# A change to a kernel

A Trainium2 kernel in raw Bass for eight cores. Each change is traced through the code before it is run; then its result is given, and at the end why.

## The inputs

The reference program's inputs, by name, type and shape, before any split over the cores:

~~~text
L0_attn_x: float32 [8, 256, 256]
L0_attn_wq: float32 [256, 2048]
L0_attn_wk: float32 [256, 2048]
L0_attn_wv: float32 [256, 2048]
L0_attn_conv_q: float32 [4, 2048]
L0_attn_conv_k: float32 [4, 2048]
L0_attn_conv_v: float32 [4, 2048]
L0_attn_wfa: float32 [256, 128]
L0_attn_wfb: float32 [128, 16]
L0_attn_wb: float32 [256, 16]
L0_attn_wga: float32 [256, 128]
L0_attn_wgb: float32 [128, 2048]
L0_attn_a_log: float32 [16]
L0_attn_dt_bias: float32 [16]
L0_attn_o_norm_w: float32 [128]
L0_attn_wo: float32 [2048, 256]
L0_attn_ln1_w: float32 [256]
L0_attn_ln2_w: float32 [256]
L0_attn_w_gate: float32 [256, 1024]
L0_attn_w_up: float32 [256, 1024]
L0_attn_w_down: float32 [1024, 256]
L0_ffn_router_w: float32 [256, 8]
L0_ffn_Wa: float32 [8, 256, 128]
L0_ffn_Wb: float32 [8, 128, 256]
~~~

## The kernel

This version passes the check below. Parts that the changes do not touch are left out, as marked.

~~~python
from contextlib import ExitStack
import concourse.bass as bass
from concourse import mybir
F32 = mybir.dt.float32
F32R = mybir.dt.float32r
U32 = mybir.dt.uint32
ALU = mybir.AluOpType
ACT = mybir.ActivationFunctionType
AX = mybir.AxisListType
LOG_EXP = "natural_log_exp_and_others"
SILU = "silu_and_others"
CORES = 8
P = 128
T, D = 256, 256
KT = D // P
TT_ = T // P
H, DH = 16, 128
TAPS = 4
NE, RANK = 8, 128
PAIRS = NE // 2
LOW, INNER = 128, 1024
NM = INNER // P
GM = 3
PER = 2
UNITS = H // PER
CH = PER * TT_
N = CH * P
WSLOTS = 4
OSLOTS = 2
SUB = 32
SUBS = P // SUB
BATCH = 2
BATCHES = UNITS // BATCH
POOL_SUMS = 6
INVERT_STEPS = (6, 10, 10)
SHARE = (0, 0, 9, 11)
ROUND_STEPS = ((2, 7, 0, 0), (0, 3, 2, 2), (0, 1, 3, 0))
FAR_BATCH = 2
PIECES = 8
PIECE = KT * INNER // PIECES
BLOCKS = BATCH * CH * SUBS
SETS = P // BLOCKS
WIDE = SUB // SETS
YSLOTS = 4
EPS = 1e-6
LN_EPS = 1e-5
FAR = -30720.0
def wait(eng, sem, value):
    if value > 0:
        eng.wait_ge(sem, value)
def spread(ap, shape, axis=2):
    return ap.unsqueeze(axis).to_broadcast(shape)
class Semaphores:
    def __init__(self, nc, ctx):
        self.nc, self.all = nc, {}
        ctx.callback(self.release)
    def __call__(self, name):
        if name not in self.all:
            self.all[name] = self.nc.alloc_semaphore(name=name)
        return self.all[name]
    def release(self):
        self.nc.clear_and_free_semaphores(list(self.all.values()))
        self.nc.all_engine_barrier()
class Tiles:
    pass
class Steps:
    def __init__(self, sem):
        self.sem, self.count = sem, 0
    def next(self):
        self.count += 1
        return self.sem, 1
    def wait(self, eng):
        eng.wait_ge(self.sem, self.count)
def three_products(nc, out, left, right, halves, first=True, last=True, right_low=None, **more):
    passes = [(a, b, k) for a, b in ((0, 0), (1, 0), (0, 1)) for k in range(halves)]
    for i, (a, b, k) in enumerate(passes):
        if right_low and (b, k) == (1, 0):
            nc.tensor.wait_ge(*right_low)
        done = nc.tensor.matmul(out, left(a, k), right(b, k), start=(first and i == 0),
                                stop=(last and i == len(passes) - 1), **more)
    return done
def by_chunk(x):
    return x.rearrange("p (c i) -> p c i", c=CH)
def half(ap, second):
    return ap.rearrange("p (b c) i -> p b c i", c=TT_)[:, :, second, :]
def by_tile(bank):
    return bank[:].rearrange("p (t d) -> p t d", t=TT_)
def allocate(nc, ctx):
    def sb(name, shape, dt=F32):
        place[name] = -(-nc.sbuf_base // 32) * 32
        return ctx.enter_context(nc.sbuf_tensor(name, shape, dt))
    def rounded(name, room, at, shape):
        return nc.alloc_sbuf_tensor_at(name, shape, F32R, offset=place[room] + 4 * at)[:]
    place = {}
    g = Tiles()
    g.f_stats = sb("f_stats", [P, TT_, 6])
    g.f_mv = sb("f_mv", [P, TT_, 2])
    g.a_stats = sb("a_stats", [P, TT_, 6])
    g.a_mv = sb("a_mv", [P, TT_, 2])
    g.lnv = sb("lnv", [P, TT_])
    g.rstd = sb("rstd", [P, TT_])
    g.q1 = sb("q1", [P, TT_])
    g.q2 = sb("q2", [P, TT_])
    g.q3 = sb("q3", [P, TT_])
    g.lnq = sb("lnq", [P, TT_])
    g.rn = sb("rn", [P, TT_])
    g.total = sb("total", [P, TT_])
    g.rtotal = sb("rtotal", [P, TT_])
    g.lnv2 = sb("lnv2", [P, TT_])
    g.rstd2 = sb("rstd2", [P, TT_])
    g.lnr = sb("lnr", [P, TT_])
    g.both = sb("both", [P, TT_])
    g.ms = sb("ms", [P, TT_])
    g.lnm = sb("lnm", [P, TT_])
    g.rms2 = sb("rms2", [P, TT_])
    g.logits = sb("logits", [P, TT_, NE])
    g.top = sb("top", [P, TT_, NE])
    g.topf = sb("topf", [P, TT_, NE])
    g.diff = sb("diff", [P, TT_, NE])
    g.diff2 = sb("diff2", [P, TT_, NE])
    g.ex = sb("ex", [P, TT_, NE])
    g.hit0 = sb("hit0", [P, TT_, NE])
    g.hit1 = sb("hit1", [P, TT_, NE])
    g.hits = sb("hits", [P, TT_, NE])
    g.chosen = sb("chosen", [P, TT_, NE])
    g.comb = sb("comb", [P, TT_, NE])
    g.z = sb("z", [P, TT_, H])
    g.zb = sb("zb", [P, TT_, H])
    g.az = sb("az", [P, TT_, H])
    g.ez = sb("ez", [P, TT_, H])
    g.lz = sb("lz", [P, TT_, H])
    g.ezb = sb("ezb", [P, TT_, H])
    g.softplus = sb("softplus", [P, TT_, H])
    g.decay = sb("decay", [P, H, TT_])
    g.ezb1 = sb("ezb1", [P, TT_, H])
    g.ssq = sb("u_ssq", [P, UNITS * CH])
    g.k2 = sb("u_k2", [P, UNITS * CH])
    g.q2sum = sb("u_q2sum", [P, UNITS * CH])
    g.rk = sb("u_rk", [P, UNITS * CH])
# ... lines 140 to 150 left out
    g.after = sb("after", [P, P])
# ... lines 152 to 182 left out
    g.xn = sb("xn", [P, TT_, D])
    g.xnT = sb("xnT", [P, KT, T])
# ... lines 185 to 203 left out
    g.Lb = [x.rearrange("p (j i) -> p j i", j=SUB) for x in
            (blocks[:, 0:SUB * SUB], blocks[:, SUB * SUB:], room[:, 0:SUB * SUB])]
    g.Yb = sb("Yb", [P, BATCHES, WIDE, SUB])
    g.outer = [sb(f"outer{i}", [P, SUB * WIDE // 2]) for i in range(2)]
    g.Y = [sb(f"Y{i}", [P, CH, P]) for i in range(YSLOTS)]
    g.flat = [sb(f"flat{i}", [P, SUBS, SUB]) for i in range(YSLOTS)]
# ... lines 210 to 214 left out
    g.St = sb("St", [P, PER, DH])
    g.QS = sb("QS", [P, CH, DH])
    g.O = by_chunk(g.conv[2][:])
    g.OG = g.xnT[:].rearrange("p k t -> p (k t)")
    g.og_parts = [rounded("og_hi", "experts_or_gates", 0, [P, UNITS, N]), rounded("og_lo", "Pt", 0, [P, UNITS, N])]
    g.wo_hi = rounded("wo_hi", "qT", 0, [P, UNITS, PER, D])
# ... lines 221 to 225 left out
    g.act_lo = [rounded(f"act_lo{i}", "vT", (2 + i) * N, [P, N]) for i in range(2)]
    g.h_parts = [rounded(f"h2_{part}", room, 0, [P, KT, T]) for part, room in (("hi", "hT"), ("lo", "xnT"))]
    size, low = KT * INNER, "projections_or_mlp"
    g.gate_parts = [rounded("gate_hi", "Lb", 0, [P, KT, INNER]), rounded("gate_lo", low, 0, [P, KT, INNER])]
# ... lines 230 to 234 left out
    g.first_hidden = [x[:] for x in (g.hc[0], g.hc[1], g.conv[0], g.conv[1])]
    g.xn_parts = [rounded(f"xnT_{part}", "qT", i * N, [P, KT, T]) for i, part in enumerate(("hi", "lo"))]
    g.hidden = [[rounded(f"hidden{p}_hi", "qT", (2 + p) * N, [P, N]),
                 rounded(f"hidden{p}_lo", "vT", (UNITS // 2 + p) * N, [P, N])] for p in range(PAIRS)]
    g.bank = [ctx.enter_context(nc.psum_tensor(f"bank{i}", [P, N], F32)) for i in range(8)]
    return g
def ffn_load(sp, g, S, d):
    for e in range(0, NE, 2):
        for k in range(KT):
            sp.dma_start(g.wa[:, k, e:e + 2], d["Wa"][e:e + 2, k * P:(k + 1) * P, :].rearrange("e p r -> p e r")
                         ).then_inc(S(f"experts_in{e}"), 16)
        sp.dma_start(g.wb[:, e:e + 2], d["Wb"][e:e + 2].rearrange("e r d -> r e d")).then_inc(S(f"experts_in{e}"), 16)
def first_up_load(sp, g, S, d):
    for e in range(0, NE, 2):
        for k in range(KT):
            sp.dma_start(g.wa[:, k, e:e + 2], d["Wa"][e:e + 2, k * P:(k + 1) * P, :].rearrange("e p r -> p e r")
                         ).then_inc(S(f"experts_in{e}"), 16)
def first_down_load(act, g, S, d):
    for e in range(0, NE, 2):
        act.dma_start(g.wb[:, e:e + 2], d["Wb"][e:e + 2].rearrange("e r d -> r e d")
                      ).then_inc(S(f"first_down_in{e}"), 16)
def stats_vector(nc, dve, g, S, n, x, who, stats, mv):
    for t in range(TT_):
        last = nc.vector.bn_stats(stats[:, t, :], x[:, t, :])
    last.then_inc(*g.v.next())
    g.v.wait(dve)
    nc.vector.memset(g.fence[:, 0:1], 0.0)
    for t in range(TT_):
        last = nc.vector.bn_aggr(mv[:, t, :], stats[:, t, :])
    last.then_inc(S(who + "_mv"), 1)
def expert_parts(g, p, second):
    if second:
        return g.wb[:, 2 * p:2 * p + 2], [x[:, 2 * p:2 * p + 2] for x in g.wb_parts]
    return g.wa[:, :, 2 * p:2 * p + 2], [x[:, :, 2 * p:2 * p + 2] for x in g.wa_parts]
DOWN_BANKS = (3, 4)
XT_BANKS = (0, 6)
def down_bank(g, n, e):
    return g.bank[4 + e % DOWN_BANKS[n]]
def norm_vector(nc, dve, g, S, n, x):
    stats_vector(nc, dve, g, S, n, x, "f", g.f_stats, g.f_mv)
    dve.wait_ge(S("rstd"), n + 1)
    for t in range(TT_):
        nc.vector.tensor_scalar(g.xn[:, t, :], x[:, t, :], g.f_mv[:, t, 0:1], g.rstd[:, t:t + 1], ALU.subtract,
                                ALU.mult).then_inc(S("xn"), 1)
    nc.vector.tensor_tensor(g.q1[:], g.f_mv[:, :, 1], g.rstd[:], ALU.mult).then_inc(*g.v.next())
    g.v.wait(dve)
    nc.vector.tensor_tensor(g.q2[:], g.q1[:], g.rstd[:], ALU.mult).then_inc(*g.v.next())
    g.v.wait(dve)
    nc.vector.tensor_scalar(g.q3[:], g.q2[:], float(D), 1e-24, ALU.mult, ALU.max).then_inc(S("q3"), 1)
def router_vector(nc, dve, g, S, n):
    dve.wait_ge(S("router"), n + 1)
    nc.vector.tensor_copy(g.logits[:], g.bank[1][:, 0:TT_ * NE].rearrange("p (t e) -> p t e", t=TT_)
                          ).then_inc(*g.v.next())
    g.v.wait(dve)
    nc.vector.memset(g.fence[:, 1:2], 0.0)
    for t in range(TT_):
        last = nc.vector.max(g.top[:, t, :], g.logits[:, t, :])
    last.then_inc(*g.v.next())
    g.v.wait(dve)
    nc.vector.tensor_tensor(g.diff[:], g.logits[:], g.top[:, :, 0:1].to_broadcast([P, TT_, NE]), ALU.subtract
                            ).then_inc(*g.v.next())
    for t in range(TT_):
        last = nc.vector.max_index(g.topi[:, t, :], g.top[:, t, :], g.logits[:, t, :])
    last.then_inc(*g.v.next())
    g.v.wait(dve)
    dve.wait_ge(S("rn"), n + 1)
    nc.vector.tensor_tensor(g.diff2[:], g.diff[:], spread(g.rn[:, :], [P, TT_, NE]), ALU.mult
                            ).then_inc(S("diff2"), 1)
    g.v.wait(dve)
    nc.vector.tensor_copy(g.topf[:], g.topi[:]).then_inc(*g.v.next())
    g.v.wait(dve)
    dve.wait_ge(S("iota"), 1)
    names = spread(g.iota[:, :], [P, TT_, NE], 1)
    nc.vector.tensor_tensor(g.hit0[:], names, g.topf[:, :, 0:1].to_broadcast([P, TT_, NE]), ALU.is_equal)
    nc.vector.tensor_tensor(g.hit1[:], names, g.topf[:, :, 1:2].to_broadcast([P, TT_, NE]), ALU.is_equal
                            ).then_inc(*g.v.next())
    g.v.wait(dve)
    nc.vector.tensor_tensor(g.hits[:], g.hit0[:], g.hit1[:], ALU.add).then_inc(*g.v.next())
    g.v.wait(dve)
    dve.wait_ge(S("ex"), n + 1)
    nc.vector.tensor_tensor(g.chosen[:], g.ex[:], g.hits[:], ALU.mult).then_inc(*g.v.next())
    g.v.wait(dve)
    nc.vector.tensor_reduce(g.total[:], g.chosen[:], AX.X, ALU.add).then_inc(*g.v.next())
    g.v.wait(dve)
    nc.vector.reciprocal(g.rtotal[:], g.total[:]).then_inc(*g.v.next())
    g.v.wait(dve)
    nc.vector.scalar_tensor_tensor(out=g.comb[:], in0=g.chosen[:], scalar=0.5,
                                   in1=spread(g.rtotal[:, :], [P, TT_, NE]), op0=ALU.mult, op1=ALU.mult
                                   ).then_inc(*g.v.next())
    g.v.wait(dve)
def weigh(nc, dve, g, S, n, e, x, out):
    dve.wait_ge(S("down"), n * NE + e + 1)
    for t in range(TT_):
        if e > 0:
            dve.wait_ge(S("weighed"), (n * NE + e - 1) * TT_ + t + 1)
        nc.vector.scalar_tensor_tensor(
            out=out[:, t, :], in0=down_bank(g, n, e)[:, t * D:(t + 1) * D], scalar=g.comb[:, t, e:e + 1],
            in1=(x if e == 0 else out)[:, t, :], op0=ALU.mult, op1=ALU.add).then_inc(S("weighed"), 1)
def first_vector(nc, dve, g, S):
    norm_vector(nc, dve, g, S, 0, g.x)
    dve.wait_ge(S("xT"), 2)
    nc.vector.tensor_copy(g.xnT[:, 1, :], g.bank[XT_BANKS[1]][:, 0:T]).then_inc(S("xnT"), 1)
    router_vector(nc, dve, g, S, 0)
    for e in range(NE):
        weigh(nc, dve, g, S, 0, e, g.x, g.x1)
        if e == NE // 2:
            taps_vector(nc, dve, g, S)
def second_vector(nc, dve, g, S):
    norm_vector(nc, dve, g, S, 1, g.x2)
    dve.wait_ge(S("xn_hi"), 2)
    nc.vector.tensor_tensor(g.xn_parts[1], g.bank[0][:].rearrange("p (k t) -> p k t", k=KT),
                            g.xn_parts[0].bitcast(F32), ALU.subtract).then_inc(S("xn_lo"), 1)
    nc.vector.tensor_copy(g.xnT[:], g.bank[0][:].rearrange("p (k t) -> p k t", k=KT)).then_inc(S("xnT"), 1)
    router_vector(nc, dve, g, S, 1)
    for e in range(NE):
        weigh(nc, dve, g, S, 1, e, g.x2, g.x1)
def taps_vector(nc, dve, g, S):
    dve.wait_ge(S("conv_T"), 1)
    for c in range(3):
        last = nc.vector.tensor_copy(g.taps[:, c * TAPS:(c + 1) * TAPS, :],
                                     g.bank[7][:, c * TAPS * H:(c + 1) * TAPS * H].rearrange("p (t h) -> p t h", t=TAPS))
    last.then_inc(S("taps_T"), 1)
def norm_scalar(nc, act, g, S, n):
    act.wait_ge(S("f_mv"), n + 1)
    nc.scalar.activation(g.lnv[:], g.f_mv[:, :, 1], ACT.Ln, bias=LN_EPS).then_inc(*g.a.next())
    g.a.wait(act)
    nc.scalar.activation(g.rstd[:], g.lnv[:], ACT.Exp, scale=-0.5).then_inc(S("rstd"), 1)
def length_scalar(nc, act, g, S, n):
    act.wait_ge(S("q3"), n + 1)
    nc.scalar.activation(g.lnq[:], g.q3[:], ACT.Ln, scale=float(2 ** 40)).then_inc(*g.a.next())
    g.a.wait(act)
    nc.scalar.activation(g.rn[:], g.lnq[:], ACT.Exp, scale=-0.5, bias=13.862943611198906).then_inc(S("rn"), 1)
def router_scalar(nc, act, g, S, n):
    act.wait_ge(S("diff2"), n + 1)
    nc.scalar.activation(g.ex[:], g.diff2[:], ACT.Exp).then_inc(S("ex"), 1)
def first_scalar(nc, act, g, S):
    def hidden(p):
        act.wait_ge(S("up"), p + 1)
        nc.scalar.activation(g.first_hidden[p], g.bank[2 + p % 2][:], ACT.Copy).then_inc(S("hc"), 1)
    norm_scalar(nc, act, g, S, 0)
    act.wait_ge(S("xT"), 1)
    nc.scalar.activation(g.xnT[:, 0, :], g.bank[XT_BANKS[0]][:, 0:T], ACT.Copy).then_inc(S("xn_hi"), 1)
    length_scalar(nc, act, g, S, 0)
    hidden(0)
    router_scalar(nc, act, g, S, 0)
    for p in range(1, PAIRS):
        hidden(p)
# ... lines 382 to 386 left out
    def hidden(p):
        act.wait_ge(S("up"), PAIRS + p + 1)
        wait(act, S("hc_lo"), p - 1)
        nc.scalar.activation(g.hc[p % 2][:], g.bank[2 + p % 2][:], ACT.Copy)
        nc.scalar.activation(g.hidden[p][0], g.bank[2 + p % 2][:], ACT.Copy).then_inc(S("hc"), 1)
# ... lines 392 to 395 left out
def router_tensor(nc, pe, g, S):
    pe.wait_ge(S("router_in"), 16)
    for t in range(TT_):
        for k in range(KT):
            last = nc.tensor.matmul(g.bank[1][:, t * NE:(t + 1) * NE], g.xnT[:, k, t * P:(t + 1) * P],
                                    g.router[:, k, :], start=(k == 0), stop=(k == KT - 1))
    last.then_inc(S("router"), 1)
def first_tensor(nc, pe, g, S):
    for k in range(KT):
        for t in range(TT_):
            pe.wait_ge(S("xn"), t + 1)
            last = nc.tensor.transpose(g.bank[XT_BANKS[k]][:, t * P:(t + 1) * P], g.xn[:, t, k * P:(k + 1) * P],
                                       g.ident[:])
        last.then_inc(S("xT"), 1)
    warm(nc, g, 2)
    def up(p):
        pe.wait_ge(S(f"experts_in{2 * p}"), 16 * KT)
        wait(pe, S("hc"), p - 1)
        for i in range(2):
            for k in range(KT):
                if p == i == 0:
                    pe.wait_ge(S(("xn_hi", "xnT")[k]), 1)
                last = nc.tensor.matmul(g.bank[2 + p % 2][:, i * T:(i + 1) * T], g.wa[:, k, 2 * p + i, :],
                                        g.xnT[:, k, :], start=(k == 0), stop=(k == KT - 1))
        last.then_inc(S("up"), 1)
    def down(p):
        pe.wait_ge(S(f"first_down_in{2 * p}"), 16)
        pe.wait_ge(S("hc"), p + 1)
        for i in range(2):
            e = 2 * p + i
            wait(pe, S("weighed"), max(e - DOWN_BANKS[0] + 1, 0) * TT_)
            for t in range(TT_):
                last = nc.tensor.matmul(down_bank(g, 0, e)[:, t * D:(t + 1) * D],
                                        g.first_hidden[p][:, i * T + t * P:i * T + (t + 1) * P], g.wb[:, e, :],
                                        start=True, stop=True)
            last.then_inc(S("down"), 1)
# ... lines 432 to 440 left out
def second_tensor(nc, pe, g, S):
    pe.wait_ge(S("xn"), 2 * TT_)
    for k in range(KT):
        for t in range(TT_):
# ... lines 445 to 448 left out
    def up(p):
        if p == 0:
            pe.wait_ge(S("xn_hi"), 2)
        pe.wait_ge(S("experts_split"), 2 * p + 1)
        wait(pe, S("hc"), PAIRS + p - 1)
        for i in range(2):
            last = three_products(nc, g.bank[2 + p % 2][:, i * T:(i + 1) * T],
                                  lambda part, k: g.wa_parts[part][:, k, 2 * p + i, :],
                                  lambda part, k: g.xn_parts[part][:, k, :], KT,
                                  right_low=(S("xn_lo"), 1) if p == i == 0 else None)
        last.then_inc(S("up"), 1)
    def down(p):
        pe.wait_ge(S("experts_split"), 2 * p + 2)
        pe.wait_ge(S("hc"), PAIRS + p + 1)
        pe.wait_ge(S("hc_lo"), p + 1)
        for i in range(2):
            e = 2 * p + i
            wait(pe, S("weighed"), (NE + max(e - DOWN_BANKS[1] + 1, 0)) * TT_)
            for t in range(TT_):
                last = three_products(nc, down_bank(g, 1, e)[:, t * D:(t + 1) * D],
                                      lambda part, k: g.hidden[p][part][:, i * T + t * P:i * T + (t + 1) * P],
                                      lambda part, k: g.wb_parts[part][:, e, :], 1)
            last.then_inc(S("down"), 1)
    up(0)
    pe.wait_ge(S("xnT"), 2)
    router_tensor(nc, pe, g, S)
    up(1)
    for p in range(PAIRS):
        if p + 2 < PAIRS:
            up(p + 2)
        down(p)
def second_pool(nc, pool, g, S):
    for p in range(PAIRS):
        for second in range(2):
            w, parts = expert_parts(g, p, second)
            pool.wait_ge(S(f"experts_in{2 * p}"), 16 * (KT + KT + 1))
            nc.gpsimd.tensor_copy(parts[0], w).then_inc(*g.p.next())
            g.p.wait(pool)
            nc.gpsimd.tensor_tensor(parts[1], w, parts[0].bitcast(F32), ALU.subtract).then_inc(S("experts_split"), 1)
    for p in range(PAIRS):
        pool.wait_ge(S("hc"), PAIRS + p + 1)
        nc.gpsimd.tensor_tensor(g.hidden[p][1], g.hc[p % 2][:], g.hidden[p][0].bitcast(F32), ALU.subtract
                                ).then_inc(S("hc_lo"), 1)
def gates_vector(nc, dve, g, S):
# ... lines 493 to 502 left out
    for t in range(TT_):
        nc.vector.tensor_scalar(g.xn[:, t, :], g.x1[:, t, :], g.a_mv[:, t, 0:1], g.both[:, t:t + 1],
                                ALU.subtract, ALU.mult).then_inc(S("hid"), 1)
    dve.wait_ge(S("rstd2"), 1)
    for t in range(TT_):
# ... lines 508 to 513 left out
    nc.vector.tensor_tensor(g.z[:], g.bank[4][:, 0:TT_ * H].rearrange("p (t h) -> p t h", t=TT_),
                            spread(g.dtb[:, :], [P, TT_, H], 1), ALU.add).then_inc(S("z"), 1)
    nc.vector.tensor_scalar(g.zb[:], g.bank[4][:, TT_ * H:2 * TT_ * H].rearrange("p (t h) -> p t h", t=TT_), -1.0, 80.0,
                            ALU.mult, ALU.min).then_inc(S("zb"), 1)
    dve.wait_ge(S("lz"), 1)
    nc.vector.scalar_tensor_tensor(out=g.softplus[:], in0=g.z[:], scalar=0.0, in1=g.lz[:], op0=ALU.max, op1=ALU.add
# ... lines 520 to 525 left out
def beta_vector(nc, dve, g, S):
    dve.wait_ge(S("ezb"), 1)
    nc.vector.tensor_scalar(g.ezb1[:], g.ezb[:], 1.0, None, ALU.add).then_inc(*g.v.next())
    g.v.wait(dve)
    nc.vector.reciprocal(g.beta[:].rearrange("p h t -> p t h"), g.ezb1[:]).then_inc(S("beta"), 1)
    dve.wait_ge(S("eg"), 1)
    nc.vector.tensor_scalar(g.neg_eg[:], g.eg[:], -1.0, None, ALU.mult)
def gates_scalar(nc, act, g, S):
# ... lines 534 to 541 left out
    nc.scalar.activation(g.ea[:], g.a_log[:], ACT.Exp).then_inc(S("ea"), 1)
    act.wait_ge(S("hidT"), 1)
    for k in range(KT):
        last = nc.scalar.activation(g.hT[:, k, :], g.bank[0][:, k * T:(k + 1) * T], ACT.Copy, scale=g.ln1[:, k:k + 1])
# ... lines 546 to 548 left out
def gate_functions(nc, act, g, S):
    act.wait_ge(S("z"), 1)
    nc.scalar.activation(g.az[:], g.z[:], ACT.Abs).then_inc(*g.a.next())
    g.a.wait(act)
    nc.scalar.activation(g.ez[:], g.az[:], ACT.Exp, scale=-1.0).then_inc(*g.a.next())
    g.a.wait(act)
    nc.scalar.activation(g.lz[:], g.ez[:], ACT.Ln, bias=1.0).then_inc(S("lz"), 1)
    act.wait_ge(S("zb"), 1)
    nc.scalar.activation(g.ezb[:], g.zb[:], ACT.Exp).then_inc(S("ezb"), 1)
def warm(nc, g, products, bank=7):
    for _ in range(products):
        nc.tensor.matmul(g.bank[bank][:, 0:P], g.ident[:], g.ident[:], start=True, stop=True)
def taps_tensor(nc, pe, g, S):
    pe.wait_ge(S("conv_in"), 48)
    for c in range(3):
        last = nc.tensor.transpose(g.bank[7][:, c * TAPS * H:(c + 1) * TAPS * H], g.conv_rows[:, c, :],
                                   g.ident[0:TAPS * H, 0:TAPS * H])
    last.then_inc(S("conv_T"), 1)
def gates_tensor(nc, pe, g, S):
    pe.wait_ge(S("taps_T"), 1)
    warm(nc, g, 18)
    for k in range(KT):
        for t in range(TT_):
            pe.wait_ge(S("hid"), t + 1)
            last = nc.tensor.transpose(g.bank[0][:, k * T + t * P:k * T + (t + 1) * P], g.xn[:, t, k * P:(k + 1) * P],
                                       g.ident[:])
    last.then_inc(S("hidT"), 1)
    warm(nc, g, 4)
    pe.wait_ge(S("hT"), 1)
# ... lines 578 to 582 left out
def gate_products(nc, pe, g, S):
    for t in range(TT_):
        for k in range(KT):
            nc.tensor.matmul(g.bank[4][:, (TT_ + t) * H:(TT_ + t + 1) * H], g.hT[:, k, t * P:(t + 1) * P],
                             g.wbeta[:, k, :], start=(k == 0), stop=(k == KT - 1))
    pe.wait_ge(S("fa"), 1)
    for t in range(TT_):
        last = nc.tensor.matmul(g.bank[4][:, t * H:(t + 1) * H], g.fa[:, t * P:(t + 1) * P], g.wfb[:], start=True,
                                stop=True)
    last.then_inc(S("gates"), 1)
def decay_sums(nc, pe, g, S):
    pe.wait_ge(S("g"), 1)
    nc.tensor.matmul(g.bank[4][:, P:P + H * TT_], g.upto[:], g.decay[:].rearrange("p h t -> p (h t)"), start=True,
                     stop=True).then_inc(S("sums"), 1)
def decay_matrix(nc, pe, g, S, u):
    if u == 0:
        pe.wait_ge(S("gateT"), 1)
        pe.wait_ge(S("taps_T"), 1)
    pe.wait_ge(S("gm"), u + 1)
    wait(pe, S("Pt"), u - 1)
    bank = g.bank[6 + u % 2]
    nc.tensor.matmul(bank[:], g.after[:], g.gm[u % GM], start=True, stop=False)
    nc.tensor.matmul(bank[:], g.ident_r[:], spread(g.far_r[:, :], [P, CH, P], 1), start=False, stop=True
                     ).then_inc(S("D"), 1)
def sub(q):
    return slice(q * SUB, (q + 1) * SUB)
UP, LOW_HALF = slice(0, 2 * SUB), slice(2 * SUB, P)
def turned_bank(g, u):
    return g.bank[3 if u else 1]
def turn_inverses(nc, pe, g, S, u):
    pe.wait_ge(S(f"flat_in{u % YSLOTS}"), (u // YSLOTS + 1) * 16)
    wait(pe, S("R1"), u - 1)
    nc.tensor.transpose(turned_bank(g, u)[:, 0:P], g.flat[u % YSLOTS][:].rearrange("p s x -> p (s x)"), g.ident[:]
                        ).then_inc(S("YT"), 1)
def merge_pairs(nc, pe, g, S, a):
    pe.wait_ge(S("TT"), a + 1)
    for c in range(CH):
        for q in (0, 2):
            last = nc.tensor.matmul(g.bank[1][sub(q + 1), c * SUB:(c + 1) * SUB], g.Lt[sub(q), a, c, sub(q + 1)],
                                    g.TT[sub(q), c, sub(0)], start=True, stop=True,
                                    tile_position=(q * SUB, (q + 1) * SUB))
    last.then_inc(S("F"), 1)
def turn_values(nc, pe, g, S, a):
    wait(pe, S("Vn"), a)
    for j in range(CH):
        last = nc.tensor.transpose(g.bank[0][:, j * P:(j + 1) * P], g.vT[:, a, j * P:(j + 1) * P], g.ident[:])
    last.then_inc(S("VT"), 1)
def finish_pairs(nc, pe, g, S, a):
    Y, bM = g.Y[a % YSLOTS], g.bank[1]
    pe.wait_ge(S(f"y_in{a % YSLOTS}"), (a // YSLOTS + 1) * 16 * SUBS)
    pe.wait_ge(S("F1"), a + 1)
    for c in range(CH):
        for q in (0, 2):
            nc.tensor.matmul(bM[sub(q), c * SUB:(c + 1) * SUB], g.F1[sub(q + 1), c, :], Y[sub(q + 1), c, sub(q + 1)],
                             start=True, stop=True, tile_position=((q + 1) * SUB, q * SUB))
        last = nc.tensor.matmul(bM[sub(1), (CH + c) * SUB:(CH + c + 1) * SUB], Y[sub(1), c, sub(1)],
                                g.F1[sub(1), c, :], start=True, stop=True, tile_position=(SUB, SUB))
    last.then_inc(S("X"), 1)
def merge_halves(nc, pe, g, S, a):
    pe.wait_ge(S("merged"), a + 1)
    for c in range(CH):
        last = nc.tensor.matmul(g.bank[1][LOW_HALF, c * 2 * SUB:(c + 1) * 2 * SUB], g.Lt[UP, a, c, LOW_HALF],
                                g.TT[UP, c, :], start=True, stop=True, tile_position=(0, 2 * SUB))
    last.then_inc(S("F'"), 1)
def finish_halves(nc, pe, g, S, a):
    pe.wait_ge(S("F2"), a + 1)
    for c in range(CH):
        last = nc.tensor.matmul(g.bank[1][UP, c * 2 * SUB:(c + 1) * 2 * SUB], g.F2[LOW_HALF, c, :],
                                g.Y[a % YSLOTS][LOW_HALF, c, LOW_HALF], start=True, stop=True,
                                tile_position=(2 * SUB, 0))
    last.then_inc(S("X'"), 1)
def copy_inverses(nc, act, g, S, u):
    act.wait_ge(S("YT"), u + 1)
    wait(act, S("F'"), u)
    act.wait_ge(S("blank"), 1)
    turned = turned_bank(g, u)[:, 0:P].rearrange("p (c i) -> p c i", c=CH)
    nc.scalar.activation(g.TT[sub(1), :, sub(1)], turned[sub(1)], ACT.Copy)
    nc.scalar.activation(g.TT[:, :, sub(0)], turned, ACT.Copy).then_inc(S("TT"), 1)
def copy_pairs(nc, act, g, S, a):
    act.wait_ge(S("F"), a + 1)
    for q in (1, 3):
        last = nc.scalar.activation(g.F1[sub(q)], g.bank[1][sub(q), 0:CH * SUB].rearrange("p (c i) -> p c i", c=CH),
                                    ACT.Copy)
    last.then_inc(S("F1"), 1)
def copy_merged(nc, act, g, S, a):
    act.wait_ge(S("X"), a + 1)
    nc.scalar.activation(g.TT[sub(1), :, sub(0)],
                         g.bank[1][sub(1), CH * SUB:2 * CH * SUB].rearrange("p (c i) -> p c i", c=CH),
                         ACT.Copy, scale=-1.0)
    for q in (2, 0):
        last = nc.scalar.activation(g.Y[a % YSLOTS][sub(q), :, sub(q + 1)],
                                    g.bank[1][sub(q), 0:CH * SUB].rearrange("p (c i) -> p c i", c=CH), ACT.Copy,
                                    scale=-1.0)
        if q == 2:
            last.then_inc(S("merged"), 1)
def copy_lower_half(nc, act, g, S, a):
    act.wait_ge(S("F'"), a + 1)
    nc.scalar.activation(g.F2[LOW_HALF], g.bank[1][LOW_HALF, 0:CH * 2 * SUB].rearrange("p (c i) -> p c i", c=CH),
                         ACT.Copy).then_inc(S("F2"), 1)
def copy_halves(nc, act, g, S, a):
    act.wait_ge(S("X'"), a + 1)
    nc.scalar.activation(g.Y[a % YSLOTS][UP, :, LOW_HALF],
                         g.bank[1][UP, 0:CH * 2 * SUB].rearrange("p (c i) -> p c i", c=CH), ACT.Copy, scale=-1.0
                         ).then_inc(S("Y"), 1)
def cols(u):
    return slice(u * CH, (u + 1) * CH)
VECTOR_TAPS = (3, 3, 2)
def taps_done(u, c, steps=None):
    return u * sum(VECTOR_TAPS) + sum(VECTOR_TAPS[:c]) + (VECTOR_TAPS[c] if steps is None else steps)
def front_vector(nc, dve, g, S):
# ... lines 693 to 706 left out
    def norm_sums(u):
        dve.wait_ge(S("k2"), u + 1)
        nc.vector.tensor_scalar(g.ssq[:, cols(u)], g.k2[:, cols(u)], EPS, None, ALU.add).then_inc(S("ssq"), 1)
    def norm_inverse(u):
        dve.wait_ge(S("ssq"), u + 1)
        nc.vector.reciprocal(g.rk[:, cols(u)], g.ssq[:, cols(u)]).then_inc(*g.v.next())
    def norm_beta(u):
        g.v.wait(dve)
        nc.vector.tensor_tensor(g.cs[:, cols(u)], g.rk[:, cols(u)],
                                g.beta[:].rearrange("p h t -> p (h t)")[:, cols(u)], ALU.mult).then_inc(*g.v.next())
    def lower(u):
        dve.wait_ge(S("KK"), u + 1)
        g.v.wait(dve)
        dve.wait_ge(S("Pt"), u + 1)
        for j in range(CH):
            last = nc.vector.scalar_tensor_tensor(
                out=g.Lt[:, u, j, :], in0=g.bank[5][:, j * P:(j + 1) * P], scalar=g.cs[:, u * CH + j:u * CH + j + 1],
                in1=g.Pt[:, u, j, :], op0=ALU.mult, op1=ALU.mult)
        last.then_inc(S("Lt"), 1)
    def scores(u):
        dve.wait_ge(S("KQ"), u + 1)
        dve.wait_ge(S("Kd"), u + 1)
        dve.wait_ge(S("Lt"), u + 1)
        nc.vector.tensor_tensor(g.Pt[:, u], by_chunk(g.bank[6][:]), g.Pt[:, u], ALU.mult).then_inc(S("QK"), 1)
    steps = [(0, c, step) for c in range(3) for step in range(VECTOR_TAPS[c])]
    for u in range(UNITS):
# ... lines 733 to 759 left out
def front_scalar(nc, act, g, S):
    def tap(u, c):
        act.wait_ge(S("qkv"), 3 * u + c + 1)
        wait(act, S("qkv_silu"), 3 * (u - 1) + c + 1)
        for s, room in ((0, g.conv[c]), (1, g.second))[:TAPS - VECTOR_TAPS[c]]:
            if s:
                act.wait_ge(S("second_blank"), 1)
                wait(act, S("v_sum"), u)
            for hh in range(PER):
                at = hh * T
                last = nc.scalar.activation(room[:, at + s:at + T], g.bank[c][:, at:at + T - s], ACT.Copy,
                                            scale=g.taps[:, c * TAPS + TAPS - 1 - s, u * PER + hh:u * PER + hh + 1])
        last.then_inc(S("tap"), 1)
    def silu(u, c):
        if c < 2:
            act.wait_ge(S("taps"), taps_done(u, c))
        else:
            act.wait_ge(S("v_sum"), u + 1)
        nc.scalar.activation((g.qT, g.kT, g.vT)[c][:, u, :], g.conv[c][:], ACT.Silu).then_inc(S("qkv_silu"), 1)
    def squares(u, bank, ready, room, sums, done):
        act.wait_ge(S(ready), u + 1)
        for j in range(CH):
            last = nc.scalar.activation(room[:, j, :], bank[:, j * P:(j + 1) * P], ACT.Square,
                                        accum_out=sums[:, u * CH + j:u * CH + j + 1])
        last.then_inc(S(done), 1)
    def keys(u):
        act.wait_ge(S("Pt"), u + 1)
        for i in range(PER):
            j = i * TT_
            last = nc.scalar.activation(g.Kd[:, u, i, :], g.bank[3][:, j * P:(j + 1) * P], ACT.Copy,
                                        scale=g.Pt[:, u, j, P - 1:P])
        last.then_inc(S("Kd"), 1)
    def decays(u):
        act.wait_ge(S("D"), u + 1)
        nc.scalar.activation(g.Pt[:, u], by_chunk(g.bank[6 + u % 2][:]), ACT.Exp).then_inc(S("Pt"), 1)
    def square_room(u):
        return by_chunk(g.gT[:, u, :]) if u < UNITS - 1 else by_chunk(g.conv[2][:])
    def gate(u):
        act.wait_ge(S("gate"), u + 1)
        wait(act, S("q2s"), u + (u < UNITS - 1))
        nc.scalar.activation(g.gT[:, u, :], g.bank[7][:], ACT.Silu).then_inc(S("gT"), 1)
# ... lines 801 to 841 left out
    def project(u, c):
        pe.wait_ge(S(f"unit_in{u % WSLOTS}"), (u // WSLOTS + 1) * 64)
        wait(pe, S("taps"), taps_done(u - 1, c))
        for hh in range(PER):
            for k in range(KT):
                last = nc.tensor.matmul(g.bank[c][:, hh * T:(hh + 1) * T],
                                        g.wqkv[:, u % WSLOTS, c, k, hh * DH:(hh + 1) * DH], g.hT[:, k, :],
                                        start=(k == 0), stop=(k == KT - 1))
        last.then_inc(S("qkv"), 1)
    def turn(u, bank, x, name):
        for j in range(CH):
            last = nc.tensor.transpose(bank[:, j * P:(j + 1) * P], x[:, u, j * P:(j + 1) * P], g.ident[:])
        last.then_inc(S(name), 1)
    def products(u, bank, x, name):
        for j in range(CH):
            at = slice(j * P, (j + 1) * P)
            last = nc.tensor.matmul(bank[:, at], g.kT[:, u, at], x[:, u, at], start=True, stop=True)
        last.then_inc(S(name), 1)
    def gate(u):
        wait(pe, S("gT"), u)
        for hh in range(PER):
            last = nc.tensor.matmul(g.bank[7][:, hh * T:(hh + 1) * T], g.wgb[:, u % WSLOTS, hh * DH:(hh + 1) * DH],
                                    g.gateT[:], start=True, stop=True)
        last.then_inc(S("gate"), 1)
# ... lines 866 to 915 left out
def lb_slot(z):
    return z % 3
def vector_steps(z):
    return 2 * sum(SHARE[:z + 1])
def pool_steps(z):
    return 2 * sum(SUB - 1 - x for x in SHARE[:z + 1])
def invert(eng, ops, own, outer, g, S, z, j):
    Lb, Y = g.Lb[lb_slot(z)], g.Yb[:, z]
    if j == 0:
        eng.wait_ge(S(f"lb_in{lb_slot(z)}"), (z // 3 + 1) * 16 * SETS)
    elif j == SHARE[z]:
        eng.wait_ge(S("vector_inv"), vector_steps(z))
# ... lines 928 to 933 left out
    own.wait(eng)
    ops.tensor_tensor(Y[:, 0:width, j + 1:], Y[:, 0:width, j + 1:], terms, ALU.subtract).then_inc(*own.next())
SPLIT_UNITS = UNITS - 2
def back_vector(nc, dve, g, S):
    turns = [(z, j) for z in range(BATCHES) for j in range(SHARE[z])]
    steps = Steps(S("vector_inv"))
    def some_steps(r, part):
        if r < len(ROUND_STEPS):
            for _ in range(min(ROUND_STEPS[r][part], len(turns))):
                invert(dve, nc.vector, steps, g.outer[1], g, S, *turns.pop(0))
    def add_projected(p, hh):
        dve.wait_ge(S("proj"), p * PER + hh + 1)
        dve.wait_ge(S("fo"), p + 1)
        wait(dve, S("added"), p * PER + hh)
        for t in range(TT_):
            j = hh * TT_ + t
            last = nc.vector.scalar_tensor_tensor(
                out=g.res[:, t, :], in0=g.bank[6 + hh][:, t * D:(t + 1) * D],
                scalar=g.fo[:, p * CH + j:p * CH + j + 1], in1=g.res[:, t, :], op0=ALU.mult, op1=ALU.add)
            if t == TT_ - 1 or (p, hh) == (UNITS - 1, PER - 1):
                last.then_inc(S("added"), 1)
    for r in range(UNITS + 3):
        a, b, o, p = r, r - 1, r - 2, r - 3
        if 0 <= b < UNITS:
            dve.wait_ge(S("W0"), b + 1)
            wait(dve, S("Om"), b - 1)
            nc.vector.tensor_tensor(half(g.U[b % 2], 0), half(by_chunk(g.bank[2][:]), 0),
                                    spread(g.cs[:, cols(b)].rearrange("p (b c) -> p b c", c=TT_)[:, :, 0],
                                           [P, PER, DH]), ALU.mult).then_inc(S("U0"), 1)
        if p >= UNITS - 2:
            add_projected(p, 0)
        some_steps(r, 0)
        if a < UNITS:
# ... lines 967 to 969 left out
            nc.vector.tensor_tensor(g.Vn[a % 2], by_chunk(g.bank[0][:]),
                                    spread(g.nk[:, cols(a)], [P, CH, DH]), ALU.mult).then_inc(S("Vn"), 1)
        some_steps(r, 1)
        if 0 <= o < UNITS:
# ... lines 974 to 993 left out
        if 0 <= b < UNITS:
            dve.wait_ge(S("W1"), b + 1)
            nc.vector.tensor_tensor(half(g.U[b % 2], 1), half(by_chunk(g.bank[2][:]), 1),
                                    spread(g.cs[:, cols(b)].rearrange("p (b c) -> p b c", c=TT_)[:, :, 1],
                                           [P, PER, DH]), ALU.mult).then_inc(S("U1"), 1)
        if 0 <= o < UNITS:
            dve.wait_ge(S("so"), o + 1)
            dve.wait_ge(S("cq"), 1)
            nc.vector.scalar_tensor_tensor(out=g.eo[:, cols(o)], in0=g.so[:, cols(o)], scalar=1.0 / DH,
                                           in1=g.cq[:, cols(o)], op0=ALU.mult, op1=ALU.add).then_inc(S("eo"), 1)
        if 0 <= p < UNITS:
            add_projected(p, 1)
        if r == 0:
            dve.wait_ge(S("q2s"), UNITS)
            nc.vector.tensor_scalar(g.cq[:], g.q2sum[:], EPS, float(DH) * EPS, ALU.add, ALU.mult).then_inc(S("cq"), 1)
        some_steps(r, 2)
        if 0 <= o < SPLIT_UNITS:
# ... lines 1011 to 1013 left out
        if 0 <= b < UNITS:
# ... lines 1015 to 1017 left out
            wait(dve, S("so"), b)
            nc.vector.tensor_tensor(g.O, by_chunk(g.bank[4][:]), g.QS[:], ALU.add).then_inc(S("O"), 1)
        some_steps(r, 3)
def key_lengths(nc, act, g, S):
    nc.scalar.preload_act_table_set(LOG_EXP)
    act.wait_ge(S("ssq"), UNITS)
    nc.scalar.activation(g.lnk[:], g.ssq[:], ACT.Ln).then_inc(*g.a.next())
    g.a.wait(act)
    nc.scalar.activation(g.nk[:], g.lnk[:], ACT.Exp, scale=0.5).then_inc(S("nk"), 1)
def back_scalar(nc, act, g, S):
    for r in range(1, UNITS + 2):
# ... lines 1029 to 1047 left out
        if 0 <= b < UNITS:
            act.wait_ge(S("QSm"), b + 1)
            wait(act, S("O"), b)
            act.wait_ge(S("QS_blank"), 1)
            for j in (1, 3):
                last = nc.scalar.activation(g.QS[:, j, :], g.bank[4][:, j * DH:(j + 1) * DH], ACT.Copy,
# ... lines 1054 to 1089 left out
    def turn_next(a):
        turn_values(nc, pe, g, S, a)
        turn_inverses(nc, pe, g, S, a)
# ... lines 1093 to 1220 left out
def mlp_tensor(nc, pe, g, S):
# ... lines 1222 to 1231 left out
    def up(p):
        for w, bank, sem, used in ((g.gate_parts, 1, "mgate", "silu"), (g.up_parts, 3, "mup", "act_m")):
            wait(pe, S(used), p - 1)
            if p == 0:
                pe.wait_ge(S("mlp_split"), 1 if w is g.gate_parts else 2)
            for i in range(2):
                m = 2 * p + i
                last = three_products(nc, g.bank[bank + p % 2][:, i * T:(i + 1) * T],
                                      lambda part, k: w[part][:, k, m * P:(m + 1) * P],
                                      lambda part, k: g.h_parts[part][:, k, :], KT,
                                      right_low=(S("h2_lo"), KT) if p == i == 0 and w is g.gate_parts else None)
            last.then_inc(S(sem), 1)
# ... lines 1244 to 1261 left out
    warm(nc, g, 15)
def split_mlp(nc, pool, g, S):
    def piece(x, i):
        rows = "p k n -> p (k n)" if len(x.shape) == 3 else "p n -> p n"
        return x.rearrange(rows)[:, i * PIECE:(i + 1) * PIECE]
    for w, parts, units in ((g.w_gate, g.gate_parts, 0), (g.w_up, g.up_parts, UNITS // 2),
                            (g.w_down, g.down_parts, UNITS)):
        pool.wait_ge(S("mlp_in"), 48)
        wait(pool, S("F'"), units)
        for i in range(PIECES):
            nc.gpsimd.tensor_copy(piece(parts[0], i), piece(w, i)).then_inc(*g.p.next())
            g.p.wait(pool)
            last = nc.gpsimd.tensor_tensor(piece(parts[1], i), piece(w, i), piece(parts[0], i).bitcast(F32),
                                           ALU.subtract)
        last.then_inc(S("mlp_split"), 1)
SMALL_LOADS = 4 + 2 + 2 * KT + 1
def program(nc, d):
    with ExitStack() as ctx:
        S = Semaphores(nc, ctx)
# ... lines 1281 to 1285 left out
        def _(sp):
# ... lines 1287 to 1300 left out
            def load_front(u):
                n = slice(u * PER * DH, (u + 1) * PER * DH)
                for c, w in enumerate((d["wq"], d["wk"], d["wv"])):
                    sp.dma_start(g.wqkv[:, u % WSLOTS, c], w[:, n].rearrange("(k p) n -> p k n", p=P)
                                 ).then_inc(S(f"unit_in{u % WSLOTS}"), 16)
            def load_gate(u):
                sp.dma_start(g.wgb[:, u % WSLOTS, :], d["wgb"][:, u * PER * DH:(u + 1) * PER * DH]
                             ).then_inc(S(f"unit_in{u % WSLOTS}"), 16)
            def load_out(u):
                sp.dma_start(g.wo[:, u % OSLOTS], d["wo"][u * PER * DH:(u + 1) * PER * DH, :].rearrange(
                    "(h p) n -> p h n", p=P)).then_inc(S(f"wo_in{u % OSLOTS}"), 16)
# ... lines 1312 to 1321 left out
            def blocks_out(u):
                sp.wait_ge(S("Lt"), u + 1)
                for s in range(SUBS):
                    sp.dma_start(Ld[u // BATCH, s, u % BATCH].rearrange("c r x -> r c x"),
                                 g.Lt[s * SUB:(s + 1) * SUB, u, :, s * SUB:(s + 1) * SUB]
                                 ).then_inc(S(f"l_out{u // BATCH % 2}"), 16)
            def blocks_in(z):
                sp.wait_ge(S(f"l_out{z % 2}"), (z // 2 + 1) * 16 * SUBS * BATCH)
                if lb_slot(z) == FAR_BATCH:
                    sp.wait_ge(S("D"), UNITS)
                elif z > FAR_BATCH:
                    sp.wait_ge(S("inv"), pool_steps(lb_slot(z)))
                for k in range(SETS):
                    sp.dma_start(g.Lb[lb_slot(z)][k * BLOCKS:(k + 1) * BLOCKS], l_flat[z]
                                 ).then_inc(S(f"lb_in{lb_slot(z)}"), 16)
            def inverses_out(z):
                sp.wait_ge(S("inv"), pool_steps(z))
                for k in range(SETS):
                    sp.dma_start(y_flat[z].rearrange("b (m k) i -> k b m i", k=SETS)[k],
                                 g.Yb[k * BLOCKS:(k + 1) * BLOCKS, z]).then_inc(S(f"y_out{z % 2}"), 16)
            def inverses_in(u):
                sp.wait_ge(S(f"y_out{u // BATCH % 2}"), (u // BATCH // 2 + 1) * 16 * SETS)
                sp.wait_ge(S("blank"), 1)
                wait(sp, S("W1"), u - YSLOTS + 1)
                sp.dma_start(g.flat[u % YSLOTS][:], y_rows[u // BATCH, u % BATCH].rearrange("s b x -> b s x")
                             ).then_inc(S(f"flat_in{u % YSLOTS}"), 16)
                for s in range(SUBS):
                    sub = slice(s * SUB, (s + 1) * SUB)
                    sp.dma_start(g.Y[u % YSLOTS][sub, :, sub], Yd[u // BATCH, s, u % BATCH].rearrange("c r x -> r c x")
                                 ).then_inc(S(f"y_in{u % YSLOTS}"), 16)
            def load_next_front(u):
                sp.wait_ge(S("qkv"), 3 * (u - WSLOTS) + 3)
                load_front(u)
                sp.wait_ge(S("gate"), u - WSLOTS + 1)
                load_gate(u)
            def load_next_out(u):
                sp.wait_ge(S("proj"), (u - OSLOTS + 1) * PER)
                load_out(u)
# ... lines 1360 to 1381 left out
            sp.dma_start(g.w_down, d["w_down"].rearrange("(m p) n -> p m n", p=P)).then_inc(S("mlp_in"), 16)
            load_next_out(3)
            inverses_out(3)
            inverses_in(6)
            inverses_in(7)
            for u in range(4, UNITS):
                load_next_out(u)
            sp.wait_ge(S("OG"), UNITS)
            ffn_load(sp, g, S, d)
            for t in range(TT_):
                sp.wait_ge(S("weighed"), (2 * NE - 1) * TT_ + t + 1)
                sp.dma_start(out_rows[:, t], g.x1[:, t]).then_inc(S("out"), 16)
            sp.wait_ge(S("out"), 16 * TT_)
        @block.gpsimd
        def _(pool):
            nc.gpsimd.memset(g.ident[:], 0.0).then_inc(*g.p.next())
            nc.gpsimd.memset(g.upto[:], 1.0).then_inc(*g.p.next())
            nc.gpsimd.memset(g.mask[:, 0, :], 1.0).then_inc(*g.p.next())
            nc.gpsimd.memset(g.mask[:, 1, :], 0.0).then_inc(*g.p.next())
            g.p.wait(pool)
            nc.gpsimd.affine_select(out=g.ident[:], in_=g.ident[:], compare_op=ALU.not_equal, fill=1.0, base=0,
                                    pattern=[[-1, P]], channel_multiplier=1).then_inc(S("masks"), 1)
            nc.gpsimd.affine_select(out=g.upto[:], in_=g.upto[:], compare_op=ALU.is_ge, fill=0.0, base=0,
                                    pattern=[[1, P]], channel_multiplier=-1).then_inc(S("masks"), 1)
            nc.gpsimd.affine_select(out=g.mask[:, 0, :], in_=g.mask[:, 0, :], compare_op=ALU.is_ge, fill=0.0, base=-1,
                                    pattern=[[-1, P]], channel_multiplier=1).then_inc(S("masks"), 1)
            nc.gpsimd.affine_select(out=g.mask[:, 1, :], in_=g.mask[:, 1, :], compare_op=ALU.is_ge, fill=FAR, base=0,
                                    pattern=[[1, P]], channel_multiplier=-1).then_inc(S("masks"), 1)
            nc.gpsimd.iota(g.iota[:], pattern=[[1, NE]], base=0, channel_multiplier=0,
                           allow_small_or_imprecise_dtypes=True).then_inc(S("iota"), 1)
            nc.gpsimd.memset(g.Yb[:], 0.0).then_inc(*g.p.next())
            g.p.wait(pool)
            for k in range(SETS):
                part = g.Yb[k * BLOCKS:(k + 1) * BLOCKS]
                nc.gpsimd.affine_select(out=part, in_=part, compare_op=ALU.not_equal, fill=1.0, base=k,
                                        pattern=[[0, BATCHES], [SETS, WIDE], [-1, SUB]], channel_multiplier=0
                                        ).then_inc(*g.p.next())
            g.p.wait(pool)
            for x in [*g.Y, g.TT]:
                last = nc.gpsimd.memset(x[:], 0.0)
            last.then_inc(S("blank"), 1)
            nc.gpsimd.memset(g.QS[:], 0.0).then_inc(S("QS_blank"), 1)
            def masked_decays(u):
                wait(pool, S("D"), u - GM + 1)
                nc.gpsimd.tensor_tensor(g.gm[u % GM], spread(g.upto[:, :], [P, CH, P], 1),
                                        spread(g.decay[:].rearrange("p h t -> p (h t)")[:, cols(u)], [P, CH, P]),
                                        ALU.mult).then_inc(S("gm"), 1)
            def sum_v(u):
                pool.wait_ge(S("taps"), taps_done(u, 2))
                nc.gpsimd.tensor_tensor(g.conv[2][:], g.conv[2][:], g.second[:], ALU.add).then_inc(S("v_sum"), 1)
            pool.wait_ge(S("down"), NE)
            nc.gpsimd.memset(g.second[:].rearrange("p (h t) -> p h t", h=PER)[:, :, 0:1], 0.0
                             ).then_inc(S("second_blank"), 1)
            pool.wait_ge(S("g"), 1)
            for u in range(UNITS):
                masked_decays(u)
            sum_v(0)
            turns = [(z, j) for z in range(BATCHES) for j in range(SHARE[z], SUB - 1)]
            steps = Steps(S("inv"))
            for u in range(1, POOL_SUMS):
                if u >= 3:
                    for _ in range(INVERT_STEPS[u - 3]):
                        invert(pool, nc.gpsimd, steps, g.outer[0], g, S, *turns.pop(0))
                sum_v(u)
            for z, j in turns:
                invert(pool, nc.gpsimd, steps, g.outer[0], g, S, z, j)
            split_mlp(nc, pool, g, S)
            pool.wait_ge(S("KS"), UNITS)
            second_pool(nc, pool, g, S)
        @block.vector
        def _(dve):
            ffn_masks(nc, dve, g, S)
            dve.wait_ge(S("x_in"), 16 * TT_)
            first_vector(nc, dve, g, S)
            gates_vector(nc, dve, g, S)
            front_vector(nc, dve, g, S)
            back_vector(nc, dve, g, S)
            mlp_vector(nc, dve, g, S)
            second_vector(nc, dve, g, S)
        @block.scalar
        def _(act):
            act.dma_start(g.x[:, 1, :], d["x"][P:T]).then_inc(S("x_in"), 16)
            act.dma_start(g.router[:], d["router_w"].rearrange("(k p) e -> p k e", p=P)).then_inc(S("router_in"), 16)
            first_down_load(act, g, S, d)
            nc.scalar.preload_act_table_set(LOG_EXP)
            first_scalar(nc, act, g, S)
            gates_scalar(nc, act, g, S)
            front_scalar(nc, act, g, S)
            back_scalar(nc, act, g, S)
            mlp_scalar(nc, act, g, S)
            second_scalar(nc, act, g, S)
        @block.tensor
        def _(pe):
            pe.wait_ge(S("masks"), 1)
            warm(nc, g, 14)
            first_tensor(nc, pe, g, S)
            gates_tensor(nc, pe, g, S)
            pe.wait_ge(S("masks_r"), 1)
            front_tensor(nc, pe, g, S)
            back_tensor(nc, pe, g, S)
            mlp_tensor(nc, pe, g, S)
            second_tensor(nc, pe, g, S)
def ffn_masks(nc, dve, g, S):
    dve.wait_ge(S("masks"), 4)
    nc.vector.tensor_copy(g.after[:], g.mask[:, 0, :])
    nc.vector.tensor_copy(g.far_r[:], g.mask[:, 1, :])
    nc.vector.tensor_copy(g.ident_r[:], g.ident[:]).then_inc(S("masks_r"), 1)
_INS = ['wq', 'wk', 'wv', 'conv_q', 'conv_k', 'conv_v', 'wfa', 'wfb', 'wb', 'wga', 'wgb', 'a_log', 'dt_bias',
        'o_norm_w', 'wo', 'ln1_w', 'ln2_w', 'w_gate', 'w_up', 'w_down']
_FFN_INS = ['router_w', 'Wa', 'Wb']
def kernel(**inputs):
# ... lines 1493 to 1498 left out
    for pre, names in (("L0_attn_", _INS), ("L0_ffn_", _FFN_INS)):
        for name in names:
            a = _np.ascontiguousarray(inputs[pre + name])
            shared[f"in_{name}_dram"] = a
            dram[name] = nc.dram_tensor(f"in_{name}_dram", a.shape, _mybir.dt.from_np(a.dtype),
                                        kind="ExternalInput").ap()
    x = _np.ascontiguousarray(inputs["L0_attn_x"])
    dram["x"] = nc.dram_tensor("in_x_dram", (T, D), F32, kind="ExternalInput").ap()
    dram["out"] = nc.dram_tensor("out_dram", (T, D), F32, kind="ExternalOutput").ap()
    for name in ("l_dram", "y_dram"):
        dram[name] = nc.dram_tensor(name, (BATCHES * BLOCKS * SUB, SUB), F32).ap()
# ... lines 1510 to 1513 left out
~~~

## The check

Each version is built for the chip and then run in the instruction-level simulator with its race detector on. The run must end, and the outputs must be finite and agree with the reference within bounds. A version can fail by a data race, a semaphore race, a deadlock, NaN or inf, wrong values, a read of memory that it has not written, or a refusal by the build. The simulator fills memory that was never written with NaN and refuses most reads of bytes that still belong to an earlier tile.

## Change 1, to the kernel above

~~~diff
--- before.py
+++ after.py
@@ -106,6 +106,8 @@
     g.rn = sb("rn", [P, TT_])
     g.total = sb("total", [P, TT_])
     g.rtotal = sb("rtotal", [P, TT_])
+    g.rtotalr = sb("rtotalr", [P, TT_])
+    g.rnr = sb("rnr", [P, TT_])
     g.lnv2 = sb("lnv2", [P, TT_])
     g.rstd2 = sb("rstd2", [P, TT_])
     g.lnr = sb("lnr", [P, TT_])
@@ -272,10 +274,10 @@
     return g.bank[4 + e % DOWN_BANKS[n]]
 def norm_vector(nc, dve, g, S, n, x):
     stats_vector(nc, dve, g, S, n, x, "f", g.f_stats, g.f_mv)
+    dve.wait_ge(S("f_mv"), n + 1)
+    for t in range(TT_):
+        nc.vector.tensor_scalar(g.xn[:, t, :], x[:, t, :], g.f_mv[:, t, 0:1], None, ALU.subtract).then_inc(S("xn"), 1)
     dve.wait_ge(S("rstd"), n + 1)
-    for t in range(TT_):
-        nc.vector.tensor_scalar(g.xn[:, t, :], x[:, t, :], g.f_mv[:, t, 0:1], g.rstd[:, t:t + 1], ALU.subtract,
-                                ALU.mult).then_inc(S("xn"), 1)
     nc.vector.tensor_tensor(g.q1[:], g.f_mv[:, :, 1], g.rstd[:], ALU.mult).then_inc(*g.v.next())
     g.v.wait(dve)
     nc.vector.tensor_tensor(g.q2[:], g.q1[:], g.rstd[:], ALU.mult).then_inc(*g.v.next())
@@ -298,7 +300,9 @@
     last.then_inc(*g.v.next())
     g.v.wait(dve)
     dve.wait_ge(S("rn"), n + 1)
-    nc.vector.tensor_tensor(g.diff2[:], g.diff[:], spread(g.rn[:, :], [P, TT_, NE]), ALU.mult
+    nc.vector.tensor_tensor(g.rnr[:], g.rn[:], g.rstd[:], ALU.mult).then_inc(*g.v.next())
+    g.v.wait(dve)
+    nc.vector.tensor_tensor(g.diff2[:], g.diff[:], spread(g.rnr[:, :], [P, TT_, NE]), ALU.mult
                             ).then_inc(S("diff2"), 1)
     g.v.wait(dve)
     nc.vector.tensor_copy(g.topf[:], g.topi[:]).then_inc(*g.v.next())
@@ -318,8 +322,10 @@
     g.v.wait(dve)
     nc.vector.reciprocal(g.rtotal[:], g.total[:]).then_inc(*g.v.next())
     g.v.wait(dve)
+    nc.vector.tensor_tensor(g.rtotalr[:], g.rtotal[:], g.rstd[:], ALU.mult).then_inc(*g.v.next())
+    g.v.wait(dve)
     nc.vector.scalar_tensor_tensor(out=g.comb[:], in0=g.chosen[:], scalar=0.5,
-                                   in1=spread(g.rtotal[:, :], [P, TT_, NE]), op0=ALU.mult, op1=ALU.mult
+                                   in1=spread(g.rtotalr[:, :], [P, TT_, NE]), op0=ALU.mult, op1=ALU.mult
                                    ).then_inc(*g.v.next())
     g.v.wait(dve)
 def weigh(nc, dve, g, S, n, e, x, out):
@@ -1409,14 +1415,8 @@
                                     pattern=[[1, P]], channel_multiplier=-1).then_inc(S("masks"), 1)
             nc.gpsimd.iota(g.iota[:], pattern=[[1, NE]], base=0, channel_multiplier=0,
                            allow_small_or_imprecise_dtypes=True).then_inc(S("iota"), 1)
+            pool.wait_ge(S("xnT"), 1)
             nc.gpsimd.memset(g.Yb[:], 0.0).then_inc(*g.p.next())
-            g.p.wait(pool)
-            for k in range(SETS):
-                part = g.Yb[k * BLOCKS:(k + 1) * BLOCKS]
-                nc.gpsimd.affine_select(out=part, in_=part, compare_op=ALU.not_equal, fill=1.0, base=k,
-                                        pattern=[[0, BATCHES], [SETS, WIDE], [-1, SUB]], channel_multiplier=0
-                                        ).then_inc(*g.p.next())
-            g.p.wait(pool)
             for x in [*g.Y, g.TT]:
                 last = nc.gpsimd.memset(x[:], 0.0)
             last.then_inc(S("blank"), 1)
@@ -1432,6 +1432,17 @@
             pool.wait_ge(S("down"), NE)
             nc.gpsimd.memset(g.second[:].rearrange("p (h t) -> p h t", h=PER)[:, :, 0:1], 0.0
                              ).then_inc(S("second_blank"), 1)
+            pool.wait_ge(S("hidT"), 1)
+            pool.wait_ge(S("blank"), 1)
+            pool.wait_ge(S("QS_blank"), 1)
+            pool.wait_ge(S("second_blank"), 1)
+            g.p.wait(pool)
+            for k in range(SETS):
+                part = g.Yb[k * BLOCKS:(k + 1) * BLOCKS]
+                nc.gpsimd.affine_select(out=part, in_=part, compare_op=ALU.not_equal, fill=1.0, base=k,
+                                        pattern=[[0, BATCHES], [SETS, WIDE], [-1, SUB]], channel_multiplier=0
+                                        ).then_inc(*g.p.next())
+            g.p.wait(pool)
             pool.wait_ge(S("g"), 1)
             for u in range(UNITS):
                 masked_decays(u)
~~~

### Trace

1. Hunks in order.
 - allocate: new SBUF `rtotalr` and `rnr`, each `[P, TT_]` fp32.
 - `norm_vector`: an added wait on `f_mv`; `xn` becomes `x - mean` without `rstd`; the `rstd` wait moves below the `xn` writes.
 - `router_vector`: `rnr = rn * rstd` feeds `diff2`, with one more step on `g.v`.
 - `router_vector`: `rtotalr = rtotal * rstd` feeds `comb`, with one more step on `g.v`.
 - Pool start: a wait `xnT` >= 1 before the `Yb` memset; the `Yb` affine_selects and their two `g.p.wait` calls leave this place.
 - Pool, after the `second` memset: waits on `hidT`, `blank`, `QS_blank`, `second_blank` and `g.p`, then the four affine_selects and a `g.p.wait`.

2. Allocation. Each new tensor is 2 × 4 = 8 bytes per partition, about 64 bytes together if padded to 32. The `rounded` tensors use offsets from `place[room]`, which is taken from `nc.sbuf_base` when the room is made, so every room and its overlay move together. The total cannot be formed because lines are left out; growth is tiny.

3. Are the values still right without `rstd`? With r = `rstd`, a per-token number, the old xn is (x - mean)·r. The router logits are linear in xn, so the new logits are the old ones divided by r, and r is positive. `max` and `max_index` choose the same experts up to rounding. The old `diff2` was diff·rn; the new is (diff/r)·(rn·r). `rn` still comes from `q3 = max(D·var·r², 1e-24)`, which the change leaves alone, so the product agrees.

4. Experts. In the first pass `hidden` is `ACT.Copy` of bank 2 + p % 2, with no nonlinearity, and `down` multiplies by `g.wb`. In the second pass `hidden` is again `ACT.Copy`, plus a low part by subtraction. The whole expert is therefore linear and its output is short by the factor r. `comb = chosen·0.5·rtotalr` puts r back, and `weigh` uses `g.comb[:, t, e:e + 1]` on token partitions, the layout that `rstd[:, t]` has. For t = 0 and 1 and e = 0, 4, 7 the scale is the right token's. Other printed readers of `g.xn` come after gates_vector writes its own scaled version. The algebra holds for n = 0 and n = 1.

5. Is `f_mv` ready for the new `xn`? `stats_vector` ends with `last.then_inc(S(who + "_mv"), 1)` on the second `bn_aggr`; "f" gives `f_mv`. The wait values are 1 for n = 0 and 2 for n = 1. The t = 0 aggregate precedes on VectorE's strict FIFO, and the Trainium skill's VectorE page warns that a per-partition scalar from the directly preceding op is read stale without a semaphore; the added `dve.wait_ge(S("f_mv"), n + 1)` supplies that wait. The form `tensor_scalar(..., scalar, None, op)` appears also in `norm_sums`, and a `[P, 1]` pointer scalar is legal there.

6. Did the old `rstd` wait protect anything that `xn` now overtakes? For n = 0, xn has no earlier reader, and banks 0 and 6 are first written by these transposes; PE's earlier `warm` uses bank 7. For n = 1, `g.x2` is input to the statistics and rests on the MLP products, which rest on h2 and on the earlier transposes, so PE has long finished reading xn from gates (`hidT` precedes `g`). Bank 0 readers in mlp and lines 445 to 448 are left out; nothing printed shows one that only ACT's `rstd` ordered. `rstd` is still waited for before `q1`.

7. Can ACT overwrite `rstd` or `rn` before the new late reads? `rtotalr` reads `rstd` in router_vector(0) and `g.v.wait(dve)` follows it. ACT writes the next `rstd` after `act.wait_ge(S("f_mv"), 2)`, which DVE raises much later in its stream. `rn` is rewritten after `q3` >= 2, equally later. Nothing overlaps.

8. New neighbours in router_vector: `rn` is waited for, then `rnr` is written with `.then_inc(*g.v.next())`, then `g.v.wait(dve)`, then `diff2` reads it. The same shape holds for `rtotal`, a wait, `rtotalr`, a wait, `comb`. `Steps.count` is advanced at build, so later `g.v` values shift consistently. All operands are in SBUF starting at partition 0, so no quadrant mismatch arises. `topf` after `diff2` reads `topi`, whose completion was already waited for before `rn`.

9. Does Pool's `xnT` wait deadlock? `xnT` is raised by DVE in `first_vector` after `xT` >= 2. DVE needs `masks` 4 and `x_in`; PE needs `masks` 1 and `xn`; ACT needs `f_mv`. Pool issues all masks and `iota` before this wait, so none of these depends on the blocked memsets. The second increment of `xnT` comes in second_vector, far after.

10. Removed Pool waits: one between the `Yb` memset and affine_select, one after the selects. The memset of `Yb` still increments `g.p`; the new `g.p.wait(pool)` before the selects covers it, so the Q7 cores are joined between write and in-place read. The Y, TT and QS memsets touch other tensors and needed neither wait. Each of `blank`, `QS_blank` and `second_blank` is raised by Pool instructions already issued above the wait, so >= 1 is reachable.

11. Does the `hidT` wait deadlock? PE raises `hidT` after `taps_T` and `hid`. Pool's next wait is `g` >= 1, and by the printed chain `hidT`, `hT`, `gates`, `z`, softplus, `g`, that one already implies `hidT`. Parts of gates_vector and gates_scalar are left out. No printed line on the way to `hidT` needs Yb.

12. Who reads `Yb` before the late affine_select? Pool's own `invert` comes after its `g.p.wait`. DVE takes turns with `SHARE = (0, 0, 9, 11)`, so its first is z = 2, j = 0, which waits on `lb_in2`. `blocks_in(2)` has `lb_slot` 2 = FAR_BATCH and waits `D` >= 8; `D` for each u waits `gm` >= u + 1; `masked_decays` is issued after the selects' `g.p.wait`. For z = 3, `blocks_in` waits `inv` >= pool_steps(0) = 62, later still. `inverses_out` waits `inv`. Every reader is ordered.

13. Writers over the delayed memsets: `inverses_in` and `copy_inverses` wait `blank`; the QS copy waits `QS_blank`. ACT's `tap`, which writes `second`, waits `second_blank`, issued before the new block. `Yb` was live from the start earlier, so a later first write overlaps no other owner.

14. Weighing: no fault was found. The riskiest access is DVE's read of the identity in `Yb` at z = 2, closed by `sp.wait_ge(S("D"), UNITS)` with `pe.wait_ge(S("gm"), u + 1)`. The scale change is exact through linearity. What remains is the omitted lines around bank 0 in the second pass. The forecast is a pass.

Verdict before the run: it passes the check (chance of passing: 90 in 100).

### Result

The version passed the check. It also gave the right result on a Trainium2 chip.

## Why change 1 passed

A near version failed with a data race:

~~~text
RaceCondition: Serialization hazard (Pool instruction with Q7 core 2 writing SBUF partitions 32-47 then Pool instruction with Q7 core 0 writing SBUF partitions 32-47): the earlier instruction is Pool instruction #21 and engine Pool is only synchronized with Pool instructions through #15 when the current instruction issues; two Q7 cores both reading, or both writing, the same 16 SBUF partitions at the same time can corrupt data and hang the Pool engine (seen on trn2 hardware). Make the Pool engine wait for the earlier instruction's completion before it issues the current one.
Earlier instruction:
[cut]
~~~

From that version to this one:

~~~diff
--- before.py
+++ after.py
@@ -1421,4 +1421,5 @@
                 last = nc.gpsimd.memset(x[:], 0.0)
             last.then_inc(S("blank"), 1)
+            nc.gpsimd.memset(g.QS[:], 0.0).then_inc(S("QS_blank"), 1)
             def masked_decays(u):
                 wait(pool, S("D"), u - GM + 1)
@@ -1433,4 +1434,7 @@
                              ).then_inc(S("second_blank"), 1)
             pool.wait_ge(S("hidT"), 1)
+            pool.wait_ge(S("blank"), 1)
+            pool.wait_ge(S("QS_blank"), 1)
+            pool.wait_ge(S("second_blank"), 1)
             g.p.wait(pool)
             for k in range(SETS):
@@ -1439,5 +1443,4 @@
                                         pattern=[[0, BATCHES], [SETS, WIDE], [-1, SUB]], channel_multiplier=0
                                         ).then_inc(*g.p.next())
-            nc.gpsimd.memset(g.QS[:], 0.0).then_inc(S("QS_blank"), 1)
             g.p.wait(pool)
             pool.wait_ge(S("g"), 1)
~~~

The place most likely to break is the Pool engine's four `affine_select` calls on `g.Yb[k * BLOCKS:(k + 1) * BLOCKS]`. `BLOCKS` is 2·4·4 = 32, so k = 1 starts at partition 32. Q7 cores are counted from an operand's start, so core 0 writes partitions 32–47 there; in a full-height memset core 2 does. The rule, from the message: Pool must wait for the earlier instruction before another core writes the same 16 partitions, whichever tensor is meant.

The near version had only `g.p.wait(pool)` for this, and `g.p` last counted the `Yb` memset. After that memset come four `Y`, one `TT` and the `second` memset: six instructions, which fits "through #15" and "#21". The pair is thus likely the `second` memset and the k = 1 select. `pool.wait_ge(S("second_blank"), 1)` orders that one, and the `blank` and `QS_blank` waits cover the others. Moving the `QS` memset ahead also removes it from directly behind the selects, where no wait separated them; that second pair was not run as a report. After the selects, `g.p.wait(pool)` holds `masked_decays`. In the kernel before the change, the two removed waits fenced the selects on both sides.

The trace in hindsight. The forecast was right, but the trace never examined the hazard that decides the case. Step 10 is false at "The Y, TT and QS memsets touch other tensors and needed neither wait": the hazard goes by partitions and cores, so the old wait after the selects did protect the selects from those full-height memsets. Step 10 then tested the new `blank`, `QS_blank` and `second_blank` waits only for being reachable, not for what they order. Step 11 calls `g` >= 1 Pool's next wait; the waits on `blank`, `QS_blank`, `second_blank` and `g.p` come before it, all on Pool's own instructions, so its conclusion stands. The scale algebra in steps 3 and 4, and the count of 62 in step 12, hold. Steps 6 and 11 rested partly on left-out lines; the pass settles those doubts for the simulator, and the correct chip run shows right values there.

To carry over. When Pool instructions that start at different partitions are moved among full-height ones, check that Pool waits for every earlier one whose Q7 cores map differently onto the same 16 partitions where both instructions read them or both write them, even when the tensors differ.
